# A change to a kernel

A Trainium2 kernel in Tile for eight cores. Each change is traced through the code before it is run; then its result is given, and at the end why.

## The reference

~~~python
import numpy as np
import jax
import jax.numpy as jnp
def _softmax(x, axis=-1):
    return jax.nn.softmax(x, axis=axis)
def _gelu(x):
    return jax.nn.gelu(x, approximate=True)
def _silu(x):
    return jax.nn.silu(x)
def _sigmoid(x):
    return jax.nn.sigmoid(x)
def _layernorm(x, axis=-1, eps=1e-05):
    m = jnp.mean(x, axis=axis, keepdims=True)
    v = jnp.var(x, axis=axis, keepdims=True)
    return (x - m) / jnp.sqrt(v + eps)
def _scatter_add(tgt, idx, src, axis=0):
    return tgt.at[idx].add(src)
def _segment_sum(src, seg, n):
    return jax.ops.segment_sum(src, seg, n)
kernel_name = 'mk_adj_resnorm_d1_adj_r2_06c082'
def setup_float32(seed: int=0):
    np.random.seed(seed)
    _w = jnp.asarray
    def _rec_inputs():
        import jax
        import jax.numpy as jnp
        _gk = jax.random.key(0)
        x = -0.0002928 + 1 * jax.random.normal(jax.random.fold_in(_gk, 1), (8, 2048, 128), jnp.float32)
        _a = jax.random.bernoulli(jax.random.fold_in(_gk, 2), 0.0078125, (8, 2048, 2048))
        _a = jnp.logical_or(_a, jnp.eye(2048, dtype=bool))
        _af = _a.astype(jnp.float32)
        _af = _af * jax.random.uniform(jax.random.fold_in(_gk, 3), (8, 2048, 2048), jnp.float32, 0.05, 1)
        adj = _af
        return (x, adj)
    x, adj = _rec_inputs()
    def _L0_gnn_setup():
        import jax, jax.numpy as jnp
        import numpy as np
        ALPHA = 0.2
        MLP_ALPHA = 0.01
        EPS = 1e-05
        def leaky(x, a):
            return jnp.where(x >= 0, x, a * x)
        key = jax.random.key(0)
        ks = jax.random.split(key, 12)
        B, N, FIN, FOUT, K = (4, 2048, 128, 128, 64)
        s = 0.05
        return {'h': jax.random.normal(ks[0], (B, N, FIN), jnp.float32), 'adj': jax.random.uniform(ks[1], (B, N, N), jnp.float32), 'W': jax.random.normal(ks[2], (FIN, FOUT), jnp.float32) * s, 'a': jax.random.normal(ks[3], (FOUT, 1), jnp.float32) * s, 'ln_g': jnp.ones((FOUT,), jnp.float32), 'ln_b': jnp.zeros((FOUT,), jnp.float32), 'W1': jax.random.normal(ks[4], (FOUT, FOUT), jnp.float32) * s, 'b1': jnp.zeros((FOUT,), jnp.float32), 'W2': jax.random.normal(ks[5], (FOUT, FOUT), jnp.float32) * s, 'b2': jnp.zeros((FOUT,), jnp.float32), 'W3': jax.random.normal(ks[6], (FOUT, FOUT), jnp.float32) * s, 'b3': jnp.zeros((FOUT,), jnp.float32), 'k': K}
    _L0_gnn_all = _L0_gnn_setup()
    _L0_gnn_in = {k: v for k, v in _L0_gnn_all.items() if k in ('W', 'a', 'ln_g', 'ln_b', 'W1', 'b1', 'W2', 'b2', 'W3', 'b3')}
    del _L0_gnn_all
    return {'x': x, 'adj': adj, 'L0_gnn_W': _L0_gnn_in['W'], 'L0_gnn_a': _L0_gnn_in['a'], 'L0_gnn_ln_g': _L0_gnn_in['ln_g'], 'L0_gnn_ln_b': _L0_gnn_in['ln_b'], 'L0_gnn_W1': _L0_gnn_in['W1'], 'L0_gnn_b1': _L0_gnn_in['b1'], 'L0_gnn_W2': _L0_gnn_in['W2'], 'L0_gnn_b2': _L0_gnn_in['b2'], 'L0_gnn_W3': _L0_gnn_in['W3'], 'L0_gnn_b3': _L0_gnn_in['b3']}
def reference_float32(x, adj, L0_gnn_W, L0_gnn_a, L0_gnn_ln_g, L0_gnn_ln_b, L0_gnn_W1, L0_gnn_b1, L0_gnn_W2, L0_gnn_b2, L0_gnn_W3, L0_gnn_b3):
    import jax
    import jax.numpy as jnp
    def _L0_gnn_ref(h, adj, W, a, ln_g, ln_b, W1, b1, W2, b2, W3, b3, k):
        import jax, jax.numpy as jnp
        import numpy as np
        ALPHA = 0.2
        MLP_ALPHA = 0.01
        EPS = 1e-05
        def leaky(x, a):
            return jnp.where(x >= 0, x, a * x)
        Wh = h @ W
        B, N, Fd = Wh.shape
        C = N // k
        Whc = Wh.reshape(B, C, k, Fd)
        e = leaky(jnp.squeeze(Whc @ a, -1), ALPHA)
        idx = jnp.arange(C)
        blocks = adj.reshape(B, C, k, C, k)[:, idx, :, idx, :]
        blocks = jnp.transpose(blocks, (1, 0, 2, 3))
        scores = jax.nn.softmax(blocks * e[..., :, None], axis=-1)
        out = jnp.einsum('bcij,bcjf->bcif', scores, Whc)
        y = leaky(out @ W1 + b1, MLP_ALPHA)
        y = leaky(y @ W2 + b2, MLP_ALPHA)
        y = y @ W3 + b3
        z = y + out
        mu = jnp.mean(z, axis=-1, keepdims=True)
        var = jnp.var(z, axis=-1, keepdims=True)
        z = (z - mu) / jnp.sqrt(var + EPS) * ln_g + ln_b
        return z.reshape(B, N, Fd)
    x = _layernorm(x + _L0_gnn_ref(x, adj, L0_gnn_W, L0_gnn_a, L0_gnn_ln_g, L0_gnn_ln_b, L0_gnn_W1, L0_gnn_b1, L0_gnn_W2, L0_gnn_b2, L0_gnn_W3, L0_gnn_b3, 64), axis=-1)
    return x
_drawn_inputs = setup_float32
def setup_float32(seed=0):
    import zlib
    import numpy as np
    out = dict(_drawn_inputs(seed))
    spreads = {'L0_gnn_ln_g': (1.0, 0.2),
     'L0_gnn_ln_b': (0.0, 0.1),
     'L0_gnn_b1': (0.0, 0.1),
     'L0_gnn_b2': (0.0, 0.1),
     'L0_gnn_b3': (0.0, 0.1)}
    factors = {'adj': 6.205, 'L0_gnn_a': 5.857}
    for name, (base, spread) in spreads.items():
        noise = np.random.default_rng([zlib.crc32(name.encode()), seed]).standard_normal(out[name].shape)
        drawn = base * np.exp(spread * noise) if base else spread * noise
        out[name] = jnp.asarray(drawn.astype(out[name].dtype))
    for name, factor in factors.items():
        out[name] = (out[name] * factor).astype(out[name].dtype)
    return out
def setup_inputs():
    return {k: jnp.asarray(v).astype(jnp.bfloat16) for k, v in setup_float32(0).items()}
def reference(**inputs):
    out = reference_float32(**{k: v.astype(jnp.float32) for k, v in inputs.items()})
    return jax.tree.map(lambda v: v.astype(jnp.bfloat16), out)
~~~

## The kernel

This version passes the check below.

~~~python
from concourse import bass, mybir
from concourse.libnrt import ArmIdentity, get_dma_mask_from_physical
BF = mybir.dt.bfloat16
F32 = mybir.dt.float32
ACTF = mybir.ActivationFunctionType
ALU = mybir.AluOpType
AX = mybir.AxisListType
ET = mybir.EngineType
SIZES = (4, 4, 4, 4)
STARTS = tuple(sum(SIZES[:c]) for c in range(len(SIZES)))
NCH = len(SIZES)
EPS = 1e-5
TAGS = {"A": 3, "Y": 3, "R": 2}
ARMS = [ArmIdentity(k, n=128) for k in range(128)]
BY_LOGICAL = {a.logical: a for a in ARMS}
def input_shard_spec():
    b = ("core_a", "core_b", "hbm")
    return {"x": (b, None, None), "adj": (b, None, None)}
def _ap(base, offset, dims):
    return bass.AP(tensor=base.tensor, offset=base.offset + offset, ap=dims)
def kernel(tc, ins, outs):
    nc = tc.nc
    x, adj, out = ins["x"], ins["adj"], outs[0]
    ab = adj[0, 0:1, 0:1]
    n0 = SIZES[0]
    n1 = SIZES[1]
    groups = ((0, n0), (n0, n1), (n0 + n1, 16 - n0 - n1))
    with tc.sbuf_pool(name="const", bufs=1) as cp, \
         tc.sbuf_pool(name="io", bufs=1) as io, \
         tc.sbuf_pool(name="work", bufs=2) as wk, \
         tc.psum_pool(name="ps", bufs=1) as ps:
        hng, adg, apg = [], [], []
        for g, (t0, n) in enumerate(groups):
            hng.append(io.tile([128, n, 128], BF, name=f"hn{g}"))
            adg.append(io.tile([128, n, 64], BF, name=f"ad{g}"))
            apg.append(io.tile([128, n, 128], BF, name=f"ap{g}"))
        def view(tiles, c):
            g = min(c, 2)
            t0 = STARTS[c] - groups[g][0]
            return tiles[g][:, t0:t0 + SIZES[c], :]
        xi = [io.tile([128, n, 128], BF, name=f"xi{c}") for c, n in enumerate(SIZES)]
        res = [io.tile([128, n, 128], BF, name=f"res{c}") for c, n in enumerate(SIZES)]
        recv = [io.tile([128, 7, n * 128], BF, name=f"recv{c}") for c, n in enumerate(SIZES)]
        ident = cp.tile([128, 128], BF, name="ident")
        nc.vector.memset(ident[:], 0.0)
        nc.gpsimd.affine_select(out=ident[:], in_=ident[:], compare_op=ALU.not_equal, fill=1.0, base=0,
                                pattern=[[-1, 128]], channel_multiplier=1)
        for t in apg:
            nc.vector.memset(t[:], 0.0)
        def load_h(g, eng):
            t0, n = groups[g]
            eng.dma_start(out=hng[g][:], in_=x[0, t0 * 128:(t0 + n) * 128, :].rearrange("(t p) f -> p t f", p=128))
        def load_adj(g, padded, eng):
            t0, n = groups[g]
            for h in range(2):
                src = _ap(ab, (2 * t0 + h) * 64 * 2049, [[2048, 64], [128 * 2049, n], [1, 64]])
                if padded:
                    dst = apg[g][h * 64:(h + 1) * 64, :, h * 64:(h + 1) * 64]
                else:
                    dst = adg[g][h * 64:(h + 1) * 64, :, :]
                eng.dma_start(out=dst, in_=src)
        def load_xi(c, eng):
            t0, n = STARTS[c], SIZES[c]
            eng.dma_start(out=xi[c][:], in_=x[0, t0 * 128:(t0 + n) * 128, :].rearrange("(p r) f -> p r f", p=128))
        wts = {n: cp.tile([128, 128], BF, name="w_" + n) for n in ("W", "W1", "W2", "W3")}
        arow = cp.tile([128, 128], BF, name="arow")
        gcol = cp.tile([128, 1], BF, name="gcol")
        brow = {n: cp.tile([128, 128], BF, name="row_" + n) for n in ("b1", "b2", "b3", "ln_b")}
        def load_row(t, src, eng):
            eng.dma_start(out=t[:], in_=_ap(src, 0, [[0, 128], [1, 128]]))
        load_h(0, nc.sync)
        nc.scalar.dma_start(out=wts["W"][:], in_=ins["L0_gnn_W"][:, :])
        load_row(arow, ins["L0_gnn_a"][0:1, 0:1], nc.scalar)
        load_adj(0, False, nc.sync)
        load_adj(0, True, nc.sync)
        nc.scalar.preload_act_table_set("natural_log_exp_and_others")
        for n in ("W1", "W2", "W3"):
            nc.gpsimd.dma_start(out=wts[n][:], in_=ins["L0_gnn_" + n][:, :])
        load_row(brow["ln_b"], ins["L0_gnn_ln_b"][0:1], nc.gpsimd)
        nc.gpsimd.dma_start(out=gcol[:], in_=ins["L0_gnn_ln_g"][:].rearrange("(p o) -> p o", o=1))
        for n in ("b1", "b2", "b3"):
            load_row(brow[n], ins["L0_gnn_" + n][0:1], nc.sync)
        for g in (1, 2):
            load_h(g, nc.sync)
            load_adj(g, False, nc.sync)
            load_adj(g, True, nc.sync)
            if g == 1:
                load_xi(0, nc.sync)
        for c in range(1, NCH):
            load_xi(c, nc.sync)
        epst = cp.tile([128, 1], F32, name="epst")
        nc.vector.memset(epst[:], EPS)
        bones = cp.tile([128, 128], BF, name="bones")
        nc.vector.memset(bones[:], 0.0)
        for h in range(2):
            nc.vector.memset(bones[h * 64:(h + 1) * 64, h * 64:(h + 1) * 64], 1.0)
        i2 = cp.tile([128, 64, 4], BF, name="i2")
        for h in range(2):
            sl = slice(h * 64, (h + 1) * 64)
            nc.vector.tensor_copy(i2[sl, :, :], ident[sl, sl].unsqueeze(2).to_broadcast([64, 64, 4]))
        cmat = cp.tile([128, 128], BF, name="cmat")
        nc.vector.tensor_scalar(cmat[:], ident[:], -1.0 / 128, None, ALU.add)
        pts = [cp.tile([128, 4, 128], BF, name=f"pt{i}") for i in range(2)]
        for t in pts:
            nc.vector.memset(t[:], 0.0)
        ones = cp.tile([128, 1], BF, name="ones")
        nc.vector.memset(ones[:], 1.0)
        i4 = cp.tile([128, 128, 4], BF, name="i4")
        nc.gpsimd.tensor_copy(i4[:], ident[:].unsqueeze(2).to_broadcast([128, 128, 4]))
        navg = cp.tile([128, 1], BF, name="navg")
        nc.vector.memset(navg[:], -1.0 / 128)
        avg = cp.tile([128, 1], BF, name="avg")
        nc.vector.memset(avg[:], 1.0 / 128)
        PE, ACT, DVE, POOL = "PE", "ACT", "DVE", "POOL"
        ops, by_name = [], {}
        def op(name, eng, dur, deps, fn, prio, alloc=None, frees=(), at=0.0):
            o = dict(name=name, eng=eng, dur=dur, deps=deps, fn=fn, prio=prio, alloc=alloc, frees=frees, at=at)
            ops.append(o)
            by_name[name] = o
        def act(cols, extra=0):
            return cols / 1.2 + 51 + extra
        def dve(cols, rate=0.96):
            return cols / rate + 69
        def pe(cols, k=1):
            return cols / 1.9 + 12 * k
        T = {}
        def psum(tag, shape, dt, name):
            return ps.tile(shape, dt, name=name, tag=tag, bufs=TAGS[tag])
        def prep_op(name, eng, pairs, deps, prio, scale=None, at=0.0, transpose=None):
            def f_mm():
                if transpose is not None:
                    p = psum("Y", [128, 128], BF, "prep_tp")
                    nc.tensor.transpose(p[:], transpose()[:], ident[:])
                else:
                    p = psum("Y", [128, 128], F32, "prep_ps")
                    for i, (l, r) in enumerate(pairs):
                        nc.tensor.matmul(p[:], T[l][:], T[r][:], start=(i == 0), stop=(i == len(pairs) - 1))
                T["ps_" + name] = p
            def f_keep():
                t = cp.tile([128, 128], BF, name=name)
                p = T["ps_" + name]
                if eng == ACT:
                    nc.scalar.activation(t[:], p[:], ACTF.Copy, scale=1.0 if scale is None else scale)
                elif scale is None:
                    nc.vector.tensor_copy(t[:], p[:])
                else:
                    nc.vector.tensor_scalar(t[:], p[:], scale, None, ALU.mult)
                T[name] = t
            op("ps_" + name, PE, 110 * max(1, len(pairs or ())), deps, f_mm, prio, alloc="Y", at=at)
            op(name, eng, act(128) if eng == ACT else dve(128), ["ps_" + name], f_keep, prio, frees=("ps_" + name,))
        T["W1"], T["W2"], T["W3"], T["C"], T["I"] = wts["W1"], wts["W2"], wts["W3"], cmat, ident
        T["b2"] = brow["b2"]
        def f_wprod():
            T["wprod"] = cp.tile([128, 128], F32, name="wprod")
            nc.vector.tensor_tensor(T["wprod"][:], wts["W"][:], arow[:], ALU.mult)
        def f_wa():
            T["wa"] = cp.tile([128, 1], BF, name="wa")
            with nc.allow_low_precision("bf16 attention vector"):
                nc.vector.tensor_reduce(T["wa"][:], T["wprod"][:], AX.X, ALU.add)
        op("wprod", DVE, 202, [], f_wprod, -2, at=3600)
        op("wa", DVE, 202, ["wprod"], f_wa, -2)
        prep_op("WT", ACT, None, [], 0.4, transpose=lambda: wts["W"], at=3300)
        prep_op("W1p", DVE, [("WT", "W1")], ["WT"], 0.4, at=4000)
        prep_op("W1pT", ACT, [("W1", "WT")], ["WT"], 0.5, scale=0.01, at=4000)
        prep_op("W12", DVE, [("W1pT", "W2")], ["W1pT"], 0.5, at=4900)
        prep_op("W2T", ACT, None, [], 0.5, transpose=lambda: wts["W2"], at=4900)
        prep_op("W3T", ACT, None, [], 0.5, transpose=lambda: wts["W3"], at=5400)
        prep_op("B1T", DVE, None, [], 0.5, transpose=lambda: brow["b1"], scale=0.01, at=5500)
        prep_op("B2", ACT, [("B1T", "W2"), ("I", "b2")], ["B1T"], 0.5, at=6000)
        prep_op("W3C", DVE, [("W3T", "C")], ["W3T"], 0.6)
        prep_op("W23", ACT, [("W2T", "W3C")], ["W2T", "W3C"], 0.6, scale=0.01)
        prep_op("WCt", DVE, [("WT", "C"), ("W1pT", "W23")], ["W23", "W1pT"], 0.6)
        prep_op("B2T", DVE, None, ["B2"], 0.6, transpose=lambda: T["B2"], scale=0.01)
        prep_op("B3T", ACT, None, [], 0.6, transpose=lambda: brow["b3"], at=6300)
        prep_op("B3", ACT, [("B3T", "C"), ("B2T", "W3C")], ["B3T", "B2T", "W3C"], 0.6)
        T["B1"] = brow["b1"]
        def f_dgg():
            gf = cp.tile([128, 1], F32, name="gf")
            nc.vector.tensor_copy(gf[:], gcol[:])
            T["dgg"] = cp.tile([128, 128], BF, name="dgg")
            nc.vector.tensor_scalar(T["dgg"][:], cmat[:], gf[:, 0:1], None, ALU.mult)
        op("dgg", DVE, 400, [], f_dgg, 0.7, at=6500)
        def f_lnbc():
            lsum = cp.tile([128, 1], F32, name="lsum")
            nc.vector.tensor_reduce(lsum[:], brow["ln_b"][:], AX.X, ALU.add)
            lmean = cp.tile([128, 1], F32, name="lmean")
            nc.vector.tensor_scalar(lmean[:], lsum[:], -1.0 / 128, None, ALU.mult)
            T["lnbc"] = cp.tile([128, 128], BF, name="lnbc")
            nc.vector.tensor_scalar(T["lnbc"][:], brow["ln_b"][:], lmean[:, 0:1], None, ALU.add)
        op("lnbc", DVE, 700, [], f_lnbc, 0.45, at=6000)
        def tiny(shape, name, dt=F32):
            return wk.tile(shape, dt, name=name, tag=name, bufs=3)
        def big(shape, name, bufs=2, dt=BF):
            return wk.tile(shape, dt, name=name, tag=name, bufs=bufs)
        def add_chunk(c):
            n = SIZES[c]
            N = n * 128
            K = {}
            g = min(c, 2)
            hn, ad, apd = view(hng, c), view(adg, c), view(apg, c)
            t_h = (2900, 7000, 9500)[g]
            t_a = (4000, 8200, 11500)[g]
            t_x = 8500 if c == 0 else 12000 + 500 * c
            pa, pb, pc = c + 0.3, c, c - 0.2
            def o(name, eng, dur, deps, prio, alloc=None, frees=(), at=0.0):
                def deco(fn):
                    def q(d):
                        return d[1:] if d[0] == "!" else f"{d}.{c}"
                    op(f"{name}.{c}", eng, dur, [q(d) for d in deps], fn, prio, alloc, [q(d) for d in frees], at)
                return deco
            @o("amx", DVE, dve(64 * n), [], pa, at=t_a)
            def _():
                K["am"] = tiny([128, 2, n], "am")
                nc.vector.tensor_reduce(K["am"][:, 0, :], ad, AX.X, ALU.max)
            @o("amn", DVE, dve(64 * n), ["amx"], pa, at=t_a)
            def _():
                nc.vector.tensor_reduce(K["am"][:, 1, :], ad, AX.X, ALU.min)
            @o("htp", PE, pe(N), [], pa, alloc="A", at=t_h)
            def _():
                K["ht_ps"] = psum("A", [128, N], BF, "ht_ps")
                for m in range(n):
                    nc.tensor.transpose(K["ht_ps"][:, m * 128:(m + 1) * 128], hn[:, m, :], ident[:])
            @o("ht", ACT, act(N), ["htp"], pa, frees=["htp"])
            def _():
                K["ht"] = big([128, N], "ht")
                nc.scalar.copy(K["ht"][:], K["ht_ps"][:])
            @o("ex", PE, 2 * n * 32, ["ht", "!wa"], pa, alloc="A")
            def _():
                K["ex"] = psum("A", [128, 2, n], F32, "ex_ps")
                for m in range(n):
                    nc.tensor.matmul(K["ex"][:, 0, m:m + 1], K["ht"][:, m * 128:(m + 1) * 128], T["wa"][:], start=True, stop=True)
                hv = K["ht"][:].rearrange("k (p r) -> k r p", r=n)
                for r in range(n):
                    nc.tensor.matmul(K["ex"][:, 1, r:r + 1], hv[:, r, :], navg[:], start=True, stop=True)
            @o("e2", DVE, 70, ["ex"], pa)
            def _():
                K["e2"] = tiny([128, n], "e2")
                nc.vector.tensor_scalar(K["e2"][:], K["ex"][:, 0, :], 0.2, None, ALU.mult)
            @o("el", DVE, 73, ["e2"], pa, frees=["ex"])
            def _():
                K["el"] = tiny([128, n], "el", BF)
                nc.vector.tensor_tensor(K["el"][:], K["ex"][:, 0, :], K["e2"][:], ALU.max)
            @o("em", DVE, 77, ["el", "amn"], pa)
            def _():
                K["em"] = tiny([128, 2, n], "em")
                nc.vector.scalar_tensor_tensor(K["em"][:], K["am"][:], -1.0, K["el"][:].unsqueeze(1).to_broadcast([128, 2, n]), ALU.mult, ALU.mult)
            @o("de", DVE, dve(64 * n, 1.92), ["el"], pa)
            def _():
                K["de"] = big([128, 64, n], "de")
                nc.vector.tensor_tensor(K["de"][:], i2[:, :, 0:n], K["el"][:].unsqueeze(1).to_broadcast([128, 64, n]), ALU.mult)
            @o("nm", DVE, 73, ["em"], pa)
            def _():
                K["nm"] = tiny([128, n], "nm", BF)
                nc.vector.tensor_tensor(K["nm"][:], K["em"][:, 0, :], K["em"][:, 1, :], ALU.min)
            @o("dm", DVE, dve(64 * n, 1.92), ["nm"], pa)
            def _():
                K["dm"] = big([128, 64, n], "dm")
                nc.vector.tensor_tensor(K["dm"][:], i2[:, :, 0:n], K["nm"][:].unsqueeze(1).to_broadcast([128, 64, n]), ALU.mult)
            @o("nx", ACT, 54, ["ex"], pa + 0.2, frees=["ex"])
            def _():
                K["nx"] = tiny([128, n], "nx")
                nc.scalar.copy(K["nx"][:], K["ex"][:, 1, :])
            @o("s1", PE, pe(64 * n, n), ["de"], pa, alloc="A")
            def _():
                K["s"] = psum("A", [128, n, 64], F32, "s_ps")
                for m in range(n):
                    nc.tensor.matmul(K["s"][:, m, :], apd[:, m, :], K["de"][:, :, m], start=(m == 0), stop=False)
            @o("s2", PE, pe(64 * n, n), ["dm", "s1"], pa)
            def _():
                for m in range(n):
                    nc.tensor.matmul(K["s"][:, m, :], bones[:], K["dm"][:, :, m], start=False, stop=(m == n - 1))
            @o("exp", ACT, 2 * act(64 * n), ["s2"], pa, frees=["s1"])
            def _():
                pt = pts[c % len(pts)]
                for h in range(2):
                    sl = slice(h * 64, (h + 1) * 64)
                    nc.scalar.activation(pt[sl, 0:n, sl], K["s"][sl], ACTF.Exp)
                K["PT"] = pt[:, 0:n, :].rearrange("k m c -> k (m c)")
            @o("g", PE, pe(N, n), ["exp"], pa, alloc="A")
            def _():
                K["g"] = psum("A", [128, N], F32, "g_ps")
                for m in range(n):
                    nc.tensor.matmul(K["g"][:, m * 128:(m + 1) * 128], hn[:, m, :], K["PT"][:, m * 128:(m + 1) * 128], start=True, stop=True)
            @o("GT", ACT, act(N), ["g"], pa, frees=["g"])
            def _():
                K["GT"] = big([128, N], "GT")
                nc.scalar.copy(K["GT"][:], K["g"][:])
            @o("d", PE, n * 32, ["exp"], pa + 0.2, alloc="A")
            def _():
                K["d"] = psum("A", [128, n], F32, "d_ps")
                pv = K["PT"].rearrange("k (p r) -> k r p", r=n)
                for r in range(n):
                    nc.tensor.matmul(K["d"][:, r:r + 1], pv[:, r, :], ones[:], start=True, stop=True)
            @o("eps2", ACT, 54, ["d"], pa + 0.2, frees=["d"])
            def _():
                K["eps2"] = tiny([128, n], "eps2")
                nc.scalar.activation(K["eps2"][:], K["d"][:], ACTF.Square, scale=float(EPS ** 0.5))
            @o("xpb", POOL, 1105 * n / 4, ["!lnbc"], pa, at=t_x)
            def _():
                K["xpb"] = big([128, n, 128], "xpb", 3)
                nc.gpsimd.tensor_tensor(K["xpb"][:], xi[c][:], T["lnbc"][:].unsqueeze(1).to_broadcast([128, n, 128]), ALU.add)
            @o("xpc", POOL, 1000 * n / 4, ["xpb", "nx"], pa)
            def _():
                K["xpc"] = big([128, n, 128], "xpc", 3)
                nc.gpsimd.tensor_tensor(K["xpc"][:], K["xpb"][:], K["nx"][:].unsqueeze(2).to_broadcast([128, n, 128]), ALU.add)
            def chain(key, first, *pairs):
                if first:
                    K[key] = psum("Y", [128, N], F32, key)
                for i, (l, r, last) in enumerate(pairs):
                    nc.tensor.matmul(K[key][:], T[l][:], r, start=(first and i == 0), stop=last)
            @o("y1a", PE, pe(N), ["exp"], pb, alloc="Y")
            def _():
                chain("y1p", True, ("B1", K["PT"], False))
            @o("y1b", PE, pe(N), ["y1a", "GT", "!W1p"], pb)
            def _():
                chain("y1p", False, ("W1p", K["GT"][:], True))
            @o("y1", ACT, act(N), ["y1b"], pb, frees=["y1a"])
            def _():
                K["y1"] = big([128, N], "y1")
                nc.scalar.activation(K["y1"][:], K["y1p"][:], ACTF.Relu, scale=0.99)
            @o("y2a", PE, pe(2 * N), ["y1b", "!W12", "!B2"], pb, alloc="Y")
            def _():
                chain("y2p", True, ("B2", K["PT"], False), ("W12", K["GT"][:], False))
            @o("y2b", PE, pe(N), ["y2a", "y1"], pb)
            def _():
                chain("y2p", False, ("W2", K["y1"][:], True))
            @o("y2", ACT, act(N), ["y2b"], pb, frees=["y2a"])
            def _():
                K["y2"] = big([128, N], "y2")
                nc.scalar.activation(K["y2"][:], K["y2p"][:], ACTF.Relu, scale=0.99)
            @o("za", PE, pe(3 * N), ["y2b", "!W23", "!WCt", "!B3", "y1"], pb, alloc="Y")
            def _():
                chain("zp", True, ("B3", K["PT"], False), ("WCt", K["GT"][:], False), ("W23", K["y1"][:], False))
            @o("zb", PE, pe(N), ["za", "y2"], pb)
            def _():
                chain("zp", False, ("W3C", K["y2"][:], True))
            @o("zc", ACT, act(N), ["zb"], pb, frees=["za"])
            def _():
                K["zc"] = big([128, N], "zc")
                nc.scalar.copy(K["zc"][:], K["zp"][:])
            @o("sq", DVE, dve(N, 1.92), ["zc"], pc)
            def _():
                K["sq"] = big([128, N], "sq")
                nc.vector.tensor_tensor(K["sq"][:], K["zc"][:], K["zc"][:], ALU.mult)
            @o("ra", PE, pe(N, n), ["zc", "!dgg"], pc, alloc="R")
            def _():
                K["r"] = psum("R", [128, n, 128], F32, "r_ps")
                zv = K["zc"][:].rearrange("f (p r) -> f r p", r=n)
                for r in range(n):
                    nc.tensor.matmul(K["r"][:, r, :], zv[:, r, :], T["dgg"][:], start=(r == 0), stop=False)
            @o("v", PE, n * 32, ["sq"], pc, alloc="A")
            def _():
                K["v"] = psum("A", [128, n], F32, "v_ps")
                sqv = K["sq"][:].rearrange("f (p r) -> f r p", r=n)
                for r in range(n):
                    nc.tensor.matmul(K["v"][:, r:r + 1], sqv[:, r, :], avg[:], start=True, stop=True)
            @o("va", DVE, 73, ["v", "eps2"], pc, frees=["v"])
            def _():
                K["va"] = tiny([128, n], "va")
                nc.vector.tensor_tensor(K["va"][:], K["v"][:], K["eps2"][:], ALU.add)
            @o("lv", ACT, 97, ["va"], pc)
            def _():
                K["lv"] = tiny([128, n], "lv")
                nc.scalar.activation(K["lv"][:], K["va"][:], ACTF.Ln)
            @o("std", ACT, 97, ["lv"], pc)
            def _():
                K["std"] = tiny([128, n], "std", BF)
                nc.scalar.activation(K["std"][:], K["lv"][:], ACTF.Exp, scale=0.5)
            @o("ve", DVE, 71, ["va"], pc)
            def _():
                K["ve"] = tiny([128, n], "ve")
                nc.vector.tensor_scalar(K["ve"][:], K["va"][:], EPS, None, ALU.mult)
            @o("dg", DVE, dve(N, 1.92), ["std"], pc)
            def _():
                K["dg"] = big([128, 128, n], "dg")
                nc.vector.tensor_tensor(K["dg"][:], i4[:, :, 0:n], K["std"][:].unsqueeze(1).to_broadcast([128, 128, n]), ALU.mult)
            @o("rb", PE, pe(N, n), ["dg", "xpc", "ra"], pc)
            def _():
                for r in range(n):
                    nc.tensor.matmul(K["r"][:, r, :], K["dg"][:, :, r], K["xpc"][:, r, :], start=False, stop=(r == n - 1))
            @o("bn", DVE, 200 * n, ["rb"], pc)
            def _():
                K["st"] = tiny([128, n, 6], "st")
                for r in range(n):
                    nc.vector.bn_stats(K["st"][:, r, :], K["r"][:, r, :])
            @o("ag", DVE, 75 * n, ["bn"], pc)
            def _():
                K["mv"] = tiny([128, n, 2], "mv")
                for r in range(n):
                    nc.vector.bn_aggr(K["mv"][:, r, :], K["st"][:, r, :])
            @o("s0", DVE, 73, ["ag", "ve"], pc)
            def _():
                K["s0"] = tiny([128, n], "s0")
                nc.vector.tensor_tensor(K["s0"][:], K["mv"][:, :, 1], K["ve"][:], ALU.add)
            @o("ls", ACT, 97, ["s0"], pc)
            def _():
                K["ls"] = tiny([128, n], "ls")
                nc.scalar.activation(K["ls"][:], K["s0"][:], ACTF.Ln)
            @o("sc", ACT, 97, ["ls"], pc)
            def _():
                K["sc"] = tiny([128, n], "sc")
                nc.scalar.activation(K["sc"][:], K["ls"][:], ACTF.Exp, scale=-0.5)
            @o("f", DVE, dve(N), ["sc"], pc, frees=["ra"])
            def _():
                nc.vector.tensor_tensor(res[c][:], K["r"][:], K["sc"][:].unsqueeze(2).to_broadcast([128, n, 128]), ALU.mult)
            @o("send", POOL, 1200, ["f"], pc)
            def _():
                send(c)
        def send(c):
            n = SIZES[c]
            for arm in tc.SwitchCoreId([ET.Pool, ET.SP], n=128):
                rank = arm.logical % 8
                base = arm.logical - rank
                if rank:
                    dst = BY_LOGICAL[base]
                    mask = get_dma_mask_from_physical(arm.pa.phys, dst.pa.phys)
                    cc.remote_dma(recv[c][:, rank - 1, :], res[c][:].rearrange("p r f -> p (r f)"),
                                  remote_sem=cc.sems[c], pid=dst.pa.pnc, routing_id=dst.pa.rid,
                                  dma_engine_mask=mask)
                else:
                    if c == 0:
                        cc.wait_entry_barrier(synchronizes=[])
                    total = 0
                    for i in range(1, 8):
                        src = BY_LOGICAL[base + i]
                        total += get_dma_mask_from_physical(src.pa.phys, arm.pa.phys).bit_count()
                    cc.wait_inc(cc.sems[c], total, acquire=[recv[c][:]])
                    t0 = STARTS[c]
                    o = out[:, t0 * 128:(t0 + n) * 128, :].rearrange("b (p r) f -> p b (r f)", r=n)
                    nc.sync.dma_start(out=o[:, 0, :], in_=res[c][:].rearrange("p r f -> p (r f)"))
                    nc.sync.dma_start(out=o[:, 1:8, :], in_=recv[c][:])
        for c in range(NCH):
            add_chunk(c)
        def schedule():
            hop = {PE: 190, ACT: 150, DVE: 130, POOL: 150}
            free = {PE: 0.0, ACT: 2900.0, DVE: 2500.0, POOL: 6700.0}
            end, order = {}, []
            allocs = {t: [] for t in TAGS}
            readers = {}
            for o in ops:
                for f in o["frees"]:
                    readers.setdefault(f, []).append(o["name"])
            todo = list(ops)
            while todo:
                best = None
                for i, o in enumerate(todo):
                    if any(d not in end for d in o["deps"]):
                        continue
                    t = max([o["at"], free[o["eng"]]] + [end[d] + (hop[by_name[d]["eng"]] if by_name[d]["eng"] != PE or o["eng"] != PE else 0)
                                                         for d in o["deps"]])
                    if o["alloc"]:
                        done = allocs[o["alloc"]]
                        if len(done) >= TAGS[o["alloc"]]:
                            prev = readers[done[-TAGS[o["alloc"]]]]
                            if any(r not in end for r in prev):
                                continue
                            t = max([t] + [end[r] + hop[by_name[r]["eng"]] for r in prev])
                    key = (t, o["prio"], i)
                    if best is None or key < best[0]:
                        best = (key, o)
                (t, _, _), o = best
                end[o["name"]] = t + o["dur"]
                free[o["eng"]] = t + o["dur"]
                if o["alloc"]:
                    allocs[o["alloc"]].append(o["name"])
                order.append(o)
                todo.remove(o)
            return order
        with tc.collective(replica_groups=[list(range(8))], shared_outs=[t[:] for t in recv], sems=NCH) as cc:
            with tc.manual_schedule(engines={ET.PE, ET.Activation, ET.DVE, ET.Pool}):
                for o in schedule():
                    o["fn"]()
~~~

## The check

Each version is built for the chip and then run in the instruction-level simulator with its race detector on. The run must end, and the outputs must be finite and agree with the reference within bounds. A version can fail by a data race, a semaphore race, a deadlock, NaN or inf, wrong values, a read of memory that it has not written, or a refusal by the build. The simulator fills memory that was never written with NaN and refuses most reads of bytes that still belong to an earlier tile. Tile gives a tile its slot at its first write; tiles of one tag take their slots in the order in which the code first writes them, while other ready work may be reordered; a deadlock over slots is found when the kernel is built. The race detector takes semaphore waits and drains, with what follows from them, as order. Queue order serves between TensorE's matmuls and transposes, except in the row-tile case below; on another engine it does not order a compute instruction's write after an earlier compute instruction's read, whatever the distance. It also counts as data races, when nothing orders them, two engines on one PSUM bank and 32-partition quadrant, reads included; two matmuls from different row tiles of one tiling mode into one bank and quadrant; and two Pool instructions in which different Q7 cores both read or both write the same 16 partitions, the cores being counted from each operand's start partition. A wait on an engine's compute instruction covers its earlier compute instructions. Most reads of SBUF or PSUM bytes last written under another tensor's name are refused, padding included.

## Change 1, to the kernel above

~~~diff
--- before.py
+++ after.py
@@ -45,8 +45,9 @@
         nc.vector.memset(ident[:], 0.0)
         nc.gpsimd.affine_select(out=ident[:], in_=ident[:], compare_op=ALU.not_equal, fill=1.0, base=0,
                                 pattern=[[-1, 128]], channel_multiplier=1)
-        for t in apg:
-            nc.vector.memset(t[:], 0.0)
+        nc.vector.memset(apg[0][:], 0.0)
+        wz = cp.tile([128, 512], BF, name="wz")
+        nc.vector.memset(wz[:], 0.0)
         def load_h(g, eng):
             t0, n = groups[g]
             eng.dma_start(out=hng[g][:], in_=x[0, t0 * 128:(t0 + n) * 128, :].rearrange("(t p) f -> p t f", p=128))
@@ -88,29 +89,29 @@
                 load_xi(0, nc.sync)
         for c in range(1, NCH):
             load_xi(c, nc.sync)
-        epst = cp.tile([128, 1], F32, name="epst")
-        nc.vector.memset(epst[:], EPS)
         bones = cp.tile([128, 128], BF, name="bones")
         nc.vector.memset(bones[:], 0.0)
         for h in range(2):
             nc.vector.memset(bones[h * 64:(h + 1) * 64, h * 64:(h + 1) * 64], 1.0)
+        ones = cp.tile([128, 1], BF, name="ones")
+        nc.vector.memset(ones[:], 1.0)
+        navg = cp.tile([128, 1], BF, name="navg")
+        nc.vector.memset(navg[:], -1.0 / 128)
+        avg = cp.tile([128, 1], BF, name="avg")
+        nc.vector.memset(avg[:], 1.0 / 128)
+        pts = [cp.tile([128, 4, 128], BF, name=f"pt{i}") for i in range(2)]
+        nc.vector.memset(pts[0][:], 0.0)
         i2 = cp.tile([128, 64, 4], BF, name="i2")
         for h in range(2):
             sl = slice(h * 64, (h + 1) * 64)
             nc.vector.tensor_copy(i2[sl, :, :], ident[sl, sl].unsqueeze(2).to_broadcast([64, 64, 4]))
         cmat = cp.tile([128, 128], BF, name="cmat")
         nc.vector.tensor_scalar(cmat[:], ident[:], -1.0 / 128, None, ALU.add)
-        pts = [cp.tile([128, 4, 128], BF, name=f"pt{i}") for i in range(2)]
-        for t in pts:
-            nc.vector.memset(t[:], 0.0)
-        ones = cp.tile([128, 1], BF, name="ones")
-        nc.vector.memset(ones[:], 1.0)
         i4 = cp.tile([128, 128, 4], BF, name="i4")
         nc.gpsimd.tensor_copy(i4[:], ident[:].unsqueeze(2).to_broadcast([128, 128, 4]))
-        navg = cp.tile([128, 1], BF, name="navg")
-        nc.vector.memset(navg[:], -1.0 / 128)
-        avg = cp.tile([128, 1], BF, name="avg")
-        nc.vector.memset(avg[:], 1.0 / 128)
+        nc.gpsimd.memset(pts[1][:], 0.0)
+        for t in apg[1:]:
+            nc.gpsimd.memset(t[:], 0.0)
         PE, ACT, DVE, POOL = "PE", "ACT", "DVE", "POOL"
         ops, by_name = [], {}
         def op(name, eng, dur, deps, fn, prio, alloc=None, frees=(), at=0.0):
@@ -157,7 +158,7 @@
             T["wa"] = cp.tile([128, 1], BF, name="wa")
             with nc.allow_low_precision("bf16 attention vector"):
                 nc.vector.tensor_reduce(T["wa"][:], T["wprod"][:], AX.X, ALU.add)
-        op("wprod", DVE, 202, [], f_wprod, -2, at=3600)
+        op("wprod", DVE, 202, [], f_wprod, -2, at=3580)
         op("wa", DVE, 202, ["wprod"], f_wa, -2)
         prep_op("WT", ACT, None, [], 0.4, transpose=lambda: wts["W"], at=3300)
         prep_op("W1p", DVE, [("WT", "W1")], ["WT"], 0.4, at=4000)
@@ -198,9 +199,9 @@
             K = {}
             g = min(c, 2)
             hn, ad, apd = view(hng, c), view(adg, c), view(apg, c)
-            t_h = (2900, 7000, 9500)[g]
-            t_a = (4000, 8200, 11500)[g]
-            t_x = 8500 if c == 0 else 12000 + 500 * c
+            t_h = (2650, 7050, 10900)[g]
+            t_a = (3950, 8000, 11700)[g]
+            t_x = 9400 if c == 0 else 12200 + 450 * c
             pa, pb, pc = c + 0.3, c, c - 0.2
             def o(name, eng, dur, deps, prio, alloc=None, frees=(), at=0.0):
                 def deco(fn):
@@ -431,9 +432,18 @@
                     nc.sync.dma_start(out=o[:, 1:8, :], in_=recv[c][:])
         for c in range(NCH):
             add_chunk(c)
+        fill = ps.tile([128, 512], F32, name="fill", tag="R", bufs=TAGS["R"])
+        def filler(gap):
+            def fn():
+                left = gap * 0.75 - 40
+                while left > 110:
+                    w = min(512, int(left * 1.2) // 64 * 64)
+                    nc.tensor.matmul(fill[:, 0:w], wz[:, 0:128], wz[:, 0:w], start=True, stop=True)
+                    left -= w / 1.2
+            return dict(fn=fn)
         def schedule():
             hop = {PE: 190, ACT: 150, DVE: 130, POOL: 150}
-            free = {PE: 0.0, ACT: 2900.0, DVE: 2500.0, POOL: 6700.0}
+            free = {PE: 500.0, ACT: 2900.0, DVE: 3000.0, POOL: 6500.0}
             end, order = {}, []
             allocs = {t: [] for t in TAGS}
             readers = {}
@@ -442,7 +452,7 @@
                     readers.setdefault(f, []).append(o["name"])
             todo = list(ops)
             while todo:
-                best = None
+                cand = []
                 for i, o in enumerate(todo):
                     if any(d not in end for d in o["deps"]):
                         continue
@@ -455,12 +465,14 @@
                             if any(r not in end for r in prev):
                                 continue
                             t = max([t] + [end[r] + hop[by_name[r]["eng"]] for r in prev])
-                    key = (t, o["prio"], i)
-                    if best is None or key < best[0]:
-                        best = (key, o)
-                (t, _, _), o = best
+                    cand.append((t, o["prio"], i, o))
+                t0 = min(c[0] for c in cand)
+                t, _, _, o = min((c for c in cand if c[0] <= t0 + 80), key=lambda c: c[1:3])
+                e = o["eng"]
+                if e == PE and t < 12000 and t - free[PE] > 150:
+                    order.append(filler(t - free[PE]))
                 end[o["name"]] = t + o["dur"]
-                free[o["eng"]] = t + o["dur"]
+                free[e] = t + o["dur"]
                 if o["alloc"]:
                     allocs[o["alloc"]].append(o["name"])
                 order.append(o)
~~~

### Trace

1. Hunks, in order.
   - Hunk 1: the loop that zeroed all three `apg` tiles becomes a memset of `apg[0]` only. New `wz` [128,512] bf16 is zeroed on Vector.
   - Hunk 2: `epst` goes. `ones`, `navg`, `avg` and `pts` move up. `pts[0]` is zeroed on Vector. `pts[1]`, `apg[1]` and `apg[2]` are zeroed on GpSimd after `i4`.
   - Hunk 3: `wprod` `at=3580`.
   - Hunk 4: `t_h`, `t_a`, `t_x` estimates.
   - Hunk 5: `fill` PSUM tile, tag "R", 2 slots, and `filler`. The initial `free` values change.
   - Hunks 6 and 7: the pick in `schedule()` takes the best priority within 80 ns of the earliest start. Fillers go into PE gaps while `t < 12000`.

2. Removed name. `epst` was written and never read: `eps2` uses `scale=float(EPS ** 0.5)` and `ve` uses the constant `EPS`. No reader is left without its tile.

3. `wz` and space. It is 512 × 2 = 1024 bytes per partition, written whole by `nc.vector.memset(wz[:], 0.0)` before any filler reads it. The growth is small, and the pools' sum stays far below the about 208 KiB of a partition. Both matmul operands, `wz[:, 0:128]` and `wz[:, 0:w]`, are bf16 in SBUF, which is legal.

4. Moved constants. `ones`, `navg` and `avg` are each written whole before `ex`, `d` and `v` are traced. `pts[0]` and `pts[1]` are zeroed before `exp` writes their diagonal blocks, and `exp` is traced only in the final loop. The order memset, then `exp`, holds under Tile's dependency tracking although one memset now sits on another engine. Chunks 2 and 3 reuse the two tiles and again write only diagonal blocks, so the off-diagonal zeros survive.

5. `apg`, group 0. `groups` is (0,4), (4,4), (8,8). `nc.vector.memset(apg[0][:], 0.0)` is traced before `load_adj(0, True, nc.sync)`. That load fills `apg[0][0:64, :, 0:64]` and `apg[0][64:128, :, 64:128]`. The result is diagonal blocks of adjacency with zeros elsewhere, as chunk 0 needs.

6. `apg`, groups 1 and 2. Who zeroes, and when? The loads are traced in `for g in (1, 2):` with `load_adj(g, True, nc.sync)`, followed by `for c in range(1, NCH): load_xi(c, nc.sync)`. Only after that come `bones`, the small constants, `i2`, `cmat` and `i4`, and then `for t in apg[1:]: nc.gpsimd.memset(t[:], 0.0)`. Before the change the memset stood above the definition of `load_h`, ahead of every load. It now stands behind them, and it covers the whole tile `t[:]`.

7. Could the scheduler hoist the GpSimd memset before the DMAs? Both write the same bytes of `apg[1]`. Tile records write-after-write dependencies from the order in which the code traces the accesses, so the later memset is made to wait for both DMA halves to land. There is therefore no data race and no uninitialised byte. The memset simply lands last. No later line writes `apg[1]` or `apg[2]`; the only later use is `apd = view(apg, c)` read in `s1`.

8. Consequence by chunk.
   - Chunk 0: `g = 0`, so `apd` is intact.
   - Chunk 1: `g = 1`, and `apd` is all zeros.
   - Chunks 2 and 3: `g = 2`, slices 0:4 and 4:8 of `apg[2]`, all zeros.

   In `s1` the product `apd[:, m, :]`ᵀ · `de[:, :, m]` is then zero. `s2` adds `bones`ᵀ · `dm`, which places row i's `nm` in column i for all 64 rows j of the block. So `exp` gives exp(nm_i) for every j, a uniform attention over 64 nodes.

9. Does that stay within a tolerance? The diagonal of `adj` is 6.205 × uniform(0.05, 1), about 3.3 on average. The weights have scale 0.05, and `a` is multiplied by 5.857. Wh then has spread about 0.57 and e about 0.57 × √128 × 0.29 ≈ 1.9. Diagonal scores have a magnitude of several units while most others are 0. The true softmax is often close to picking the row itself (positive e) or to excluding it, unlike uniform. `out` feeds the residual, and the normalised result is added to x at unit scale. The error is of order one for 12 of the 16 row tiles.

10. Is it finite? `nm` is min(−max·e, −min·e) ≤ 0, because `ad` is nonnegative and its row minimum is almost always 0. `d` becomes 64·exp(nm). At nm = −40 that is tiny but positive. `va` adds `v`, the mean square of the centred `zc`, to the squared term. Underflow would need nm below about −87, with e near −70 × 0.2 or positive e near 14, which lies beyond seven spreads. GT scales with the same exp(nm) as `d`, so `v` shrinks with it, quadratically. At nm = −40, e⁻⁸⁰ is still a normal fp32 number. Typical row values are far milder, so NaN is not the expected sign.

11. Filler slots: can `fill` deadlock tag "R"? The first PE work starts near 2650 with `free[PE]` = 500. The gap is 2150 and left = 1572.5, giving widths 512, 512, 512 and then int(292.5 × 1.2) = 351, cut to 320. So `fill` is written first, `r.0` takes the second slot, and `r.1` needs `fill` released after its last filler, or `r.0` released after `f.0`. Would a filler follow `ra.1` on PE? Chunk 1 has `amx` at 8000 and `nm` near 9100. `exp` then ends near 10400 and `GT` near 11500, followed by y1, y2 and zc in series, so `ra.1` falls near 14000. PE start times never decrease, and fillers require `t < 12000`, so all of them precede `ra.1`. No cycle forms. `r.2` waits for `f.0`, which `schedule()` models.

12. Filler races. The fillers write one 2 KiB bank from TensorE alone, with full 128 rows, in queue order, and nothing reads `fill`. Widths range from 128 to 512 columns, so each stays in one bank. Tags 3 + 3 + 2 still make 8 banks.

13. Scheduler pick. Candidates have all deps in `end` and the previous slot's readers in `end`, so the emitted order stays a valid linear order. The filler dict carries only `fn`, which is all the last loop uses.

14. Pool neighbours. The late memsets may delay `xpb` on Pool while they wait for the adjacency DMAs, but those DMAs wait on nothing from Pool's later work. That can cost time and makes no cycle. All Pool operands start at partition 0, so the same Q7 cores own the same partitions.

15. Weighing. The certain fault is the ordered but misplaced zeroing of `apg[1]` and `apg[2]`, which erases the loaded adjacency on every schedule. The fillers, the moved constants and the new pick close. The run should end with finite outputs that are far off for chunks 1 to 3.

Verdict before the run: it gives wrong values (chance of passing: 4 in 100).

### Result

The version gave wrong values.

~~~text
AssertionError: relative error 4.176380e-01 > 2e-2
assert 0.4176380078420509 < 0.02
~~~

## Why change 1 failed

Another version passed the same check. Against the failing version:

~~~diff
--- before.py
+++ after.py
@@ -43,11 +43,13 @@
         recv = [io.tile([128, 7, n * 128], BF, name=f"recv{c}") for c, n in enumerate(SIZES)]
         ident = cp.tile([128, 128], BF, name="ident")
         nc.vector.memset(ident[:], 0.0)
+        wz = cp.tile([128, 512], BF, name="wz")
+        nc.vector.memset(wz[:], 0.0)
         nc.gpsimd.affine_select(out=ident[:], in_=ident[:], compare_op=ALU.not_equal, fill=1.0, base=0,
                                 pattern=[[-1, 128]], channel_multiplier=1)
         nc.vector.memset(apg[0][:], 0.0)
-        wz = cp.tile([128, 512], BF, name="wz")
-        nc.vector.memset(wz[:], 0.0)
+        for t in apg[1:]:
+            nc.vector.memset(t[:], 0.0)
         def load_h(g, eng):
             t0, n = groups[g]
             eng.dma_start(out=hng[g][:], in_=x[0, t0 * 128:(t0 + n) * 128, :].rearrange("(t p) f -> p t f", p=128))
@@ -110,8 +112,6 @@
         i4 = cp.tile([128, 128, 4], BF, name="i4")
         nc.gpsimd.tensor_copy(i4[:], ident[:].unsqueeze(2).to_broadcast([128, 128, 4]))
         nc.gpsimd.memset(pts[1][:], 0.0)
-        for t in apg[1:]:
-            nc.gpsimd.memset(t[:], 0.0)
         PE, ACT, DVE, POOL = "PE", "ACT", "DVE", "POOL"
         ops, by_name = [], {}
         def op(name, eng, dur, deps, fn, prio, alloc=None, frees=(), at=0.0):
~~~

The cause is the place of `for t in apg[1:]: nc.gpsimd.memset(t[:], 0.0)`. It is traced after `load_adj(g, True, nc.sync)` has filled `apg[1]` and `apg[2]`. Program order gives the meaning: a later write to the same bytes is made to follow the loads, so the zeros replace the adjacency. The code's trace order decides the case, together with Tile's ordering of writes to one tile.

`adg` is untouched, so `nm` is still right. But `s1` multiplies zeros for chunks 1, 2 and 3, and `s2` leaves the same `nm` for all 64 rows of a column. `exp` then yields uniform, finite attention. Chunk 0 keeps its values. The message gives only the total, 4.176380e-01 against 2e-2. The split by chunk follows from the code and is not run.

In the kernel before the change, `for t in apg:` stood ahead of the loads. The repair adds the `nc.vector.memset` loop over `apg[1:]` ahead of them again and deletes the GpSimd loop. That is a cure: the loads now write last. Moving `wz` has no bearing. A chip would be harmed too, since the ordered program itself computes the wrong result.

The trace in hindsight. The forecast was right; steps 6 to 8 decided it. Three other steps contain errors.

Step 9, "unlike uniform": a negative e is scaled by 0.2, so typically one score in 64 falls by about a unit, which is nearly uniform. About half the rows therefore change little, and "of order one for 12 of the 16 row tiles" is too broad.

Step 10, "e near −70 × 0.2": a negative `el` with a row minimum of 0 gives `nm` = 0, so only positive e matters. "Below about −87" is wrong as well: `eps2` and `v` hold squares that scale with exp(2·`nm`), and that factor leaves the normal fp32 range near `nm` = −44, which a positive e near 7 reaches when the row maximum is near 6.2.

Step 11, "`ra.1` falls near 14000": the schedule's durations and hops put it no earlier than about 15157, so its conclusion stands.

The finite, wrong result settles the doubts about NaN and about a tag "R" deadlock.

To carry over. When a whole-tile memset is moved to another engine or place, check that it is still traced before every load into that tile; Tile keeps the order in which the code writes, so a late zeroing erases the data without any race.
